# A change to a kernel

A Trainium2 kernel in Tile for eight cores. Each change is traced through the code before it is run; then its result is given, and at the end why.

## The inputs

From the reference program:

~~~python
kernel_name = 'mk_decoder_postln_d1_seqx_r4_97d4a1'
~~~

The reference program's inputs, by name, type and shape, before any split over the cores:

~~~text
x: bfloat16 [32, 128, 1024]
ctx_4096: bfloat16 [32, 128, 1024]
L0_attn_wq: bfloat16 [1024, 1024]
L0_attn_wk: bfloat16 [256, 1024]
L0_attn_wv: bfloat16 [256, 1024]
L0_attn_wo: bfloat16 [1024, 1024]
L0_xattn_weight: bfloat16 [128, 128, 3]
L0_ffn_A: bfloat16 [8, 16, 1024]
L0_ffn_B: bfloat16 [8, 1024, 16]
L0_ffn_Wr: bfloat16 [8, 1024]
L0_ffn_br: bfloat16 [8]
~~~

## The kernel

This version passes the check below.

~~~python
import math
import ml_dtypes
import numpy as np
from concourse import bass, mybir
from concourse.libnrt import PhysicalAddress, logical_to_physical_core_id
from concourse.kernels.custom_comms.operand import get_peer_info
B8 = ("core_a", "core_b", "hbm")
BF = mybir.dt.bfloat16
F32 = mybir.dt.float32
I32 = mybir.dt.int32
ACT = mybir.ActivationFunctionType
ALU = mybir.AluOpType
AX = mybir.AxisListType
ENG = mybir.EngineType
NB = 4
D = 1024
LN_EPS = 1e-5
COS_EPS = 1e-8
SCALE = 1.0 / math.sqrt(32.0)
HUGE = 3e38
SAFE = 1e18
G_BUFS = 14
def input_shard_spec():
    return {"x": (B8, None, None), "ctx_4096": (B8, None, None)}
def phys_of(logical):
    return PhysicalAddress.from_phys(logical_to_physical_core_id(logical))
def host_tables():
    ident = np.eye(128, dtype=np.float32)
    rot = np.zeros((128, 128), np.float32)
    for h in range(4):
        for d in range(16):
            rot[h * 32 + d, h * 32 + d + 16] = -1.0
            rot[h * 32 + d + 16, h * 32 + d] = 1.0
    up = np.arange(128)[None, :] >= np.arange(128)[:, None]
    mask_qk = np.where(up.T, HUGE, -HUGE).astype(np.float32)
    onehot = np.zeros((128, 64), np.float32)
    onehot[:, 31] = 1.0
    ones = np.ones((128, 128), np.float32)
    add_kq = np.where(up, 0.0, -1e30).astype(np.float32)
    bf = np.concatenate([ident, rot.T, rot, add_kq, mask_qk, ones, onehot], axis=1)
    inv = 1.0 / 10000.0 ** (np.arange(0, 32, 2, dtype=np.float32) / 32)
    fr = np.arange(128, dtype=np.float32)[:, None] * inv[None, :]
    emb = np.concatenate([fr, fr], axis=-1).T
    cs = np.concatenate([np.tile(np.cos(emb), (4, 1)), np.tile(np.sin(emb), (4, 1))], axis=1)
    return np.ascontiguousarray(bf.astype(ml_dtypes.bfloat16)), np.ascontiguousarray(cs.astype(np.float32))
def kernel(tc, ins, outs):
    nc = tc.nc
    x, ctx = ins["x"], ins["ctx_4096"]
    wq, wk, wv, wo = (ins["L0_attn_w" + s] for s in "qkvo")
    xw = ins["L0_xattn_weight"]
    fA, fB, fW, fb = (ins["L0_ffn_" + s] for s in ("A", "B", "Wr", "br"))
    out = outs[0]
    nc.scalar.preload_act_table_set("natural_log_exp_and_others")
    bf_np, cs_np = host_tables()
    bf_dram = nc.inline_tensor(bf_np, name="tab_bf")
    cs_dram = nc.inline_tensor(cs_np, name="tab_cs")
    with (
        tc.sbuf_pool(name="keep", bufs=1) as keep,
        tc.sbuf_pool(name="work", bufs=1) as work,
        tc.sbuf_pool(name="tiny", bufs=4) as tiny,
        tc.tile_pool(name="dram", bufs=1, space=bass.MemoryType.DRAM) as dram,
        tc.psum_pool(name="ps", bufs=1) as ps,
    ):
        replay = []
        def small(name):
            return ps.tile([128, 512], F32, tag="ol" if replay else "y", bufs=2 if replay else 4, name=name)
        def smallb(name):
            return ps.tile([128, 8, 128], BF, tag="y", bufs=4, name=name)
        def side(name, dtype=F32):
            return ps.tile([128, 512] if dtype == F32 else [128, 8, 128], dtype, tag="ol", bufs=2, name=name)
        def pair(name):
            t = ps.tile([128, 2, 512], F32, tag="sc", name=name)
            return [t[:, 0, :], t[:, 1, :]]
        gath = dram.tile([NB, 7, 128, D], BF, name="gath")
        wr16 = dram.tile([16, D], BF, name="wr16")
        rnd = dram.tile([NB * D + 1], F32, name="rnd")
        simd = dram.tile([2, NB * D + 4], BF, name="simd")
        x_sb = keep.tile([128, NB, D], BF, name="x_sb")
        xT = keep.tile([128, 8, 512], BF, name="xT")
        wkT = keep.tile([128, 8, 256], BF, name="wkT")
        wvT = keep.tile([128, 8, 256], BF, name="wvT")
        wqT = keep.tile([128, 8, 2, 4, 128], BF, name="wqT")
        woT = keep.tile([128, 2, 4, D], BF, name="woT")
        kT = keep.tile([128, 2, 2, 512], BF, name="kT")
        V = keep.tile([128, NB, 256], BF, name="V")
        t1 = keep.tile([128, 2, 4, 512], BF, name="t1")
        t2 = keep.tile([128, 2, 4, 512], BF, name="t2")
        attnT = keep.tile([128, 2, 4, 512], BF, name="attnT")
        S = keep.tile([128, 3, NB, D], BF, name="S")
        AT = keep.tile([128, 8, 144], BF, name="AT")
        Bt = keep.tile([128, 128, 8], BF, name="Bt")
        Wc = keep.tile([128, 3, 128], BF, name="Wc")
        brow = keep.tile([1, 8], BF, name="brow")
        tb = keep.tile([128, 832], BF, name="tb")
        cs = keep.tile([128, 256], F32, name="cs")
        epsln = keep.tile([128, 1], F32, name="epsln")
        minus_half = keep.tile([128, 1], F32, name="minus_half")
        acc = keep.tile([128, NB, 8], F32, name="acc")
        flag = keep.tile([1, 1], I32, name="flag")
        x1 = [keep.tile([128, D], BF, name=f"x1_{b}") for b in range(NB)]
        x2 = [keep.tile([128, D], BF, name=f"x2_{b}") for b in range(NB)]
        ot = [keep.tile([128, D], BF, name=f"ot_{b}") for b in range(NB)]
        loT = [keep.tile([128, 128], BF, name=f"loT_{b}") for b in range(NB)]
        ident, rotT, rot, add_kq, mask_qk, ones = (tb[:, i * 128:(i + 1) * 128] for i in range(6))
        onehot = tb[:, 768:832]
        cosb = cs[:, 0:128].unsqueeze(1).to_broadcast([128, 4, 128])
        sinb = cs[:, 128:256].unsqueeze(1).to_broadcast([128, 4, 128])
        def v4(ap):
            return ap.rearrange("p (b s) -> p b s", b=4)
        def bsl(b):
            return slice(b * 128, (b + 1) * 128)
        junk = keep.tile([128, 512], BF, name="junk")
        nc.vector.memset(junk[:], 0.0)
        nc.sync.dma_start(out=tb[:, 0:128], in_=bf_dram[:, 0:128])
        for b in range(NB):
            nc.sync.dma_start(out=x_sb[:, b, :], in_=x[b, :, :])
        p = ps.tile([128, 512], F32, tag="ol", bufs=2, name="warm")
        for _ in range(9):
            nc.tensor.matmul(p[:], junk[:, 0:128], junk[:], start=True, stop=True)
        for c in range(2):
            nc.sync.dma_start_transpose(wkT[:, :, bsl(c)], wk[bsl(c), :])
        wq_parts = []
        def load_wq(c):
            for r in range(4):
                t = work.tile([128, D], BF, tag="g", bufs=G_BUFS, name="wqn")
                nc.sync.dma_start_transpose(t[:].rearrange("p (i o) -> p i o", i=8), wq[bsl(c * 4 + r), :])
                wq_parts.append(t)
        nc.sync.dma_start(out=cs[:], in_=cs_dram[:, :])
        nc.sync.dma_start(out=tb[:, 128:832], in_=bf_dram[:, 128:832])
        load_wq(0)
        for c in range(2):
            nc.sync.dma_start_transpose(wvT[:, :, bsl(c)], wv[bsl(c), :])
        e = [work.tile([128, D], BF, tag="g", bufs=G_BUFS, name=f"cx{b}") for b in range(NB)]
        for b in range(NB):
            nc.sync.dma_start(out=e[b][:], in_=ctx[b, :, :])
        load_wq(1)
        for t in range(8):
            nc.sync.dma_start_transpose(woT[:, :, :, bsl(t)].rearrange("p c r o -> p (c r) o"), wo[bsl(t), :])
        xwn = work.tile([128, 128, 3], BF, name="xwn")
        nc.sync.dma_start(out=xwn[:], in_=xw[:, :, :])
        nc.sync.dma_start(out=brow[:], in_=fb[:].unsqueeze(0))
        for i in range(2):
            nc.sync.dma_start(out=wr16[i * 8:(i + 1) * 8, :], in_=fW[:, :])
        bn = work.tile([128, 8, 8, 16], BF, name="bn")
        nc.sync.dma_start(out=bn[:].rearrange("p h o r -> p h (o r)"),
                          in_=fB[:, :, :].rearrange("h (p o) r -> p h (o r)", o=8))
        nc.sync.dma_start_transpose(AT[:, :, 0:128], fA[:, :, :].rearrange("h r d -> (h r) d"))
        nc.sync.dma_start_transpose(AT[:, :, 128:144], wr16[:, :])
        nc.vector.memset(epsln[:], LN_EPS)
        nc.vector.memset(minus_half[:], -0.5)
        for b in range(NB):
            p = smallb("xp")
            for i in range(8):
                nc.tensor.transpose(p[:, i, :], x_sb[:, b, bsl(i)], ident)
            (nc.scalar.copy if b % 2 else nc.vector.tensor_copy)(xT[:, :, bsl(b)], p[:])
        kps = []
        for c in range(2):
            p = small("kp")
            for i in range(8):
                nc.tensor.matmul(p[:], wkT[:, i, bsl(c)], xT[:, i, :], start=(i == 0), stop=(i == 7))
            kc = work.tile([128, 512], BF, tag="kc", bufs=2, name="kc")
            ks = work.tile([128, 512], BF, tag="ks", bufs=2, name="ks")
            nc.vector.tensor_mul(v4(kc[:]), v4(p[:]), cosb)
            nc.vector.tensor_mul(v4(ks[:]), v4(p[:]), sinb)
            kps.append((kc, ks))
        for c in range(2):
            kc, ks = kps[c]
            p1, p2 = small("k1"), small("k2")
            nc.tensor.matmul(p1[:], ident, kc[:], start=True, stop=False)
            nc.tensor.matmul(p1[:], rotT, ks[:], start=False, stop=True)
            nc.scalar.copy(kT[:, 0, c, :], p1[:])
            nc.tensor.matmul(p2[:], rot, kc[:], start=True, stop=False)
            nc.tensor.matmul(p2[:], ident, ks[:], start=False, stop=True)
            nc.scalar.copy(kT[:, 1, c, :], p2[:])
        def v_proj(b):
            p = small("vp")
            for i in range(8):
                nc.tensor.matmul(p[:, 0:256], xT[:, i, bsl(b)], wvT[:, i, :], start=(i == 0), stop=(i == 7))
            nc.scalar.copy(V[:, b, :], p[:, 0:256])
        def keep_warm(n):
            p = ps.tile([128, 512], F32, tag="ol", bufs=2, name="warm")
            for _ in range(n):
                nc.tensor.matmul(p[:], junk[:, 0:128], junk[:], start=True, stop=True)
        def q_proj(c, g):
            p = small("qp")
            for i in range(8):
                nc.tensor.matmul(p[:], wqT[:, i, c, g, :], xT[:, i, :], start=(i == 0), stop=(i == 7))
            nc.vector.tensor_mul(v4(t1[:, c, g, :]), v4(p[:]), cosb)
            nc.vector.tensor_mul(v4(t2[:, c, g, :]), v4(p[:]), sinb)
        def q_perm(c):
            for r in range(4):
                nc.vector.tensor_copy(wqT[:, :, c, :, r * 32:(r + 1) * 32],
                                      wq_parts[c * 4 + r][:].rearrange("p (i g d) -> p i g d", i=8, g=4))
        q_perm(0)
        for g in range(4):
            q_proj(0, g)
        probs = {}
        def att_scores(c, b, h):
            sc = ps.tile([128, 2, 512], F32, tag="sc", name="sc")
            on_pe = c == 1
            if on_pe:
                for j in range(2):
                    nc.tensor.matmul(sc[:, j, :].rearrange("p (g q) -> p g q", g=4), ident,
                                     add_kq.unsqueeze(1).to_broadcast([128, 4, 128]), start=True, stop=False)
            for v, t in ((0, t1), (1, t2)):
                for j in range(2):
                    r = h * 2 + j
                    rs = slice(r * 32, (r + 1) * 32)
                    nc.tensor.matmul(sc[:, j, :].rearrange("p (g q) -> p g q", g=4),
                                     kT[rs, v, c, bsl(b)], t[rs, c, :, bsl(b)],
                                     start=(v == 0 and not on_pe), stop=(v == 1))
            P = work.tile([128, 2, 4, 128], BF, tag="P", bufs=4, name="P")
            Pv = P[:].rearrange("p r g q -> p (r g) q")
            nc.scalar.activation(P[:].rearrange("p r g q -> p r (g q)"), sc[:], ACT.Exp, scale=SCALE,
                                 accum_out=acc[:, b, c * 4 + h:c * 4 + h + 1])
            if not on_pe:
                nc.gpsimd.affine_select(out=Pv, in_=Pv, pattern=[[0, 8], [1, 128]], compare_op=ALU.is_ge,
                                        fill=0.0, base=0, channel_multiplier=-1)
            probs[c, b, h] = P
        def att_values(c, b, h):
            P = probs.pop((c, b, h))
            ol = ps.tile([128, 2, 2, 128], F32, tag="ol", bufs=2, name="ol")
            for u in (1, 0):
                for j in range(2):
                    hv = (c * 4 + h * 2 + j) * 32
                    lhs = ones[:, 0:32] if u else V[:, b, hv:hv + 32]
                    for g in range(4):
                        nc.tensor.matmul(ol[g * 32:(g + 1) * 32, u, j, :], lhs, P[:, j, g, :],
                                         start=True, stop=True)
            lr = work.tile([128, 2, 128], F32, tag="lr", bufs=2, name="lr")
            nc.scalar.activation(lr[:], ol[:, 1], ACT.Ln)
            rr = work.tile([128, 2, 128], F32, tag="rr", bufs=2, name="rr")
            nc.scalar.activation(rr[:], lr[:], ACT.Exp, scale=-1.0, accum_out=acc[:, b, c * 4 + 2 + h:c * 4 + 3 + h])
            nc.vector.tensor_mul(attnT[:, c, h * 2:h * 2 + 2, bsl(b)], ol[:, 0], rr[:])
        def attention_true_max(c, b):
            bs = bsl(b)
            ol = ps.tile([128, 2, 512], F32, tag="sc", name="olm")[:, 0, :]
            for r in range(4):
                rs = slice(r * 32, (r + 1) * 32)
                hv = (c * 4 + r) * 32
                s = side("sm")
                for g in range(4):
                    for v, t in ((0, t1), (1, t2)):
                        nc.tensor.matmul(s[:, bsl(g)], t[rs, c, g, bs], kT[rs, v, c, bs], start=(v == 0), stop=(v == 1))
                sm = work.tile([128, 4, 128], F32, tag="sm", name="sm")
                nc.vector.tensor_tensor(sm[:], v4(s[:]), mask_qk.unsqueeze(1).to_broadcast([128, 4, 128]), ALU.min)
                m = tiny.tile([128, 4], F32, tag="m", name="m")
                nc.vector.tensor_reduce(m[:], sm[:], axis=AX.X, op=ALU.max)
                nm = tiny.tile([128, 4], F32, tag="nmx", name="nmx")
                nc.vector.tensor_scalar(nm[:], m[:], -SCALE, None, ALU.mult)
                pm = work.tile([128, 4, 128], BF, tag="P", bufs=4, name="pm")
                z = tiny.tile([128, 4], F32, tag="zx", name="zx")
                for g in range(4):
                    nc.scalar.activation(pm[:, g, :], sm[:, g, :], ACT.Exp, bias=nm[:, g:g + 1], scale=SCALE,
                                         accum_out=z[:, g:g + 1])
                rz = tiny.tile([128, 4], F32, tag="rzx", name="rzx")
                nc.vector.reciprocal(rz[:], z[:])
                nc.vector.tensor_mul(pm[:], pm[:], rz[:].unsqueeze(2).to_broadcast([128, 4, 128]))
                pt = side("pt", BF)
                for g in range(4):
                    nc.tensor.transpose(pt[:, g, :], pm[:, g, :], ident)
                pts = work.tile([128, 512], BF, tag="ks", bufs=2, name="pts")
                nc.vector.tensor_copy(v4(pts[:]), pt[:, 0:4, :])
                for g in range(4):
                    nc.tensor.matmul(ol[g * 32:(g + 1) * 32, bsl(r)], V[:, b, hv:hv + 32], pts[:, bsl(g)],
                                     start=True, stop=True)
            nc.vector.tensor_copy(attnT[:, c, :, bs], v4(ol))
        live = {}
        def stats(key, h):
            d = live[key]
            if "st" not in d:
                d["st"] = tiny.tile([128, 2, 6], F32, tag="st", name="st")
            nc.vector.bn_stats(d["st"][:, h, :], d["y"][h][:])
        def norm_scale(key):
            d = live[key]
            mv = tiny.tile([128, 2], F32, tag="mv", name="mv")
            nc.vector.bn_aggr(mv[:], d["st"][:])
            lv = tiny.tile([128, 1], F32, tag="lv", name="lv")
            nc.gpsimd.tensor_add(lv[:], mv[:, 1:2], epsln[:])
            rs = tiny.tile([128, 1], F32, tag="rs", name="rs")
            nc.gpsimd.tensor_tensor(rs[:], lv[:], minus_half[:], ALU.pow)
            d["mv"], d["rs"] = mv, rs
        def norm_apply(key, dst):
            d = live.pop(key)
            mv, rs, y = d["mv"], d["rs"], d["y"]
            nb = tiny.tile([128, 1], F32, tag="nb", name="nb")
            nc.vector.tensor_scalar(nb[:], mv[:, 0:1], rs[:], -1.0, ALU.mult, ALU.mult)
            nc.vector.tensor_scalar(dst[:, 0:512], y[0][:], mv[:, 0:1], rs[:], ALU.subtract, ALU.mult)
            nc.scalar.activation(dst[:, 512:1024], y[1][:], ACT.Identity, bias=nb[:], scale=rs[:])
        def stage_a(b, step):
            key = ("A", b)
            if step in "xy":
                h = "xy".index(step)
                d = live.setdefault(key, {"y": []})
                if h == 1:
                    stats(key, 0)
                if len(d["y"]) == h:
                    d["y"].append(small("y1"))
                y = d["y"][h]
                hs = slice(h * 512, (h + 1) * 512)
                nc.tensor.matmul(y[:], ident, x_sb[:, b, hs], start=True, stop=False)
                for i in range(8):
                    nc.tensor.matmul(y[:], attnT[:, i // 4, i % 4, bsl(b)], woT[:, i // 4, i % 4, hs],
                                     start=False, stop=(i == 7))
            elif step == "m":
                stats(key, 1)
                norm_scale(key)
            else:
                norm_apply(key, x1[b])
        def stage_b(b, step):
            key = ("B", b)
            if step == "x":
                if key not in live:
                    y = [small("y2a"), small("y2b")]
                    g = [work.tile([128, D], BF, tag="g", bufs=G_BUFS, name=f"g{k}") for k in range(3)]
                    live[key] = {"y": y, "g": g}
                y, g = live[key]["y"], live[key]["g"]
                nc.vector.tensor_mul(g[1][:], x1[b][:], S[:, 1, b, :])
                for h in range(2):
                    hs = slice(h * 512, (h + 1) * 512)
                    nc.tensor.matmul(y[h][:], ident, x1[b][:, hs], start=True, stop=False)
                for h in range(2):
                    hs = slice(h * 512, (h + 1) * 512)
                    nc.tensor.matmul(y[h][:], Wc[:, 1, :], g[1][:, hs], start=False, stop=False)
                for k in (0, 2):
                    nc.vector.tensor_mul(g[k][:], x1[b][:], S[:, k, b, :])
            elif step == "y":
                y, g = live[key]["y"], live[key]["g"]
                for h in range(2):
                    a0 = 1 if h == 0 else 0
                    a1 = 512 if h == 0 else 511
                    nc.tensor.matmul(y[h][:, a0:512], Wc[:, 0, :], g[0][:, h * 512 + a0 - 1:h * 512 + 511],
                                     start=False, stop=False)
                    nc.tensor.matmul(y[h][:, 0:a1], Wc[:, 2, :], g[2][:, h * 512 + 1:h * 512 + 1 + a1],
                                     start=False, stop=True)
            elif step == "m":
                stats(key, 0)
                stats(key, 1)
                norm_scale(key)
            else:
                norm_apply(key, x2[b])
        def stage_c(b, step):
            key = ("C", b)
            if step == "x":
                p = side("x2p", BF)
                for i in range(8):
                    nc.tensor.transpose(p[:, i, :], x2[b][:, bsl(i)], ident)
                if key not in live:
                    live[key] = work.tile([128, D], BF, tag="g", bufs=G_BUFS, name="x2T")
                x2T = live[key]
                nc.vector.tensor_copy(x2T[:].rearrange("p (i s) -> p i s", i=8), p[:])
            elif step == "y":
                x2T = live[key]
                f = side("f1")
                for i in range(8):
                    nc.tensor.matmul(f[:, 0:136], x2T[:, bsl(i)], AT[:, i, 0:136], start=(i == 0), stop=False)
                nc.tensor.matmul(f[:, 128:136], ones[0:1, :], brow[:], start=False, stop=True)
                nm = tiny.tile([128, 1], F32, tag="nm", name="nm")
                nc.vector.tensor_reduce(nm[:], f[:, 128:136], axis=AX.X, op=ALU.max, negate=True)
                ex = tiny.tile([128, 8], F32, tag="ex", name="ex")
                z = tiny.tile([128, 1], F32, tag="z", name="z")
                nc.scalar.activation(ex[:], f[:, 128:136], ACT.Exp, bias=nm[:], accum_out=z[:])
                live[key] = f, ex, z
            else:
                f, ex, z = live.pop(key)
                rz = tiny.tile([128, 1], F32, tag="rz", name="rz")
                nc.vector.reciprocal(rz[:], z[:])
                sx = tiny.tile([128, 8], F32, tag="sx", name="sx")
                nc.vector.tensor_scalar(sx[:], ex[:], rz[:], 16.0, ALU.mult, ALU.mult)
                lo_ = work.tile([128, 8, 16], BF, tag="lo", bufs=2, name="lo")
                nc.vector.tensor_mul(lo_[:], f[:, 0:128].rearrange("p (h r) -> p h r", h=8),
                                     sx[:].unsqueeze(2).to_broadcast([128, 8, 16]))
                p = side("lop", BF)
                nc.tensor.transpose(p[:, 0, :], lo_[:].rearrange("p h r -> p (h r)"), ident)
                nc.vector.tensor_copy(loT[b][:], p[:, 0, :])
        def stage_e(b, step):
            key = ("E", b)
            if step == "x":
                if key not in live:
                    live[key] = {"y": [small("y3a"), small("y3b")] if b == NB - 1 else pair("y3")}
                y = live[key]["y"]
                for h in range(2):
                    hs = slice(h * 512, (h + 1) * 512)
                    nc.tensor.matmul(y[h][:], ident, x2[b][:, hs], start=True, stop=False)
                for h in range(2):
                    hs = slice(h * 512, (h + 1) * 512)
                    nc.tensor.matmul(y[h][:], loT[b][:], Bt[:].rearrange("p a b -> p (a b)")[:, hs],
                                     start=False, stop=True)
            elif step == "m":
                stats(key, 0)
                stats(key, 1)
                norm_scale(key)
            else:
                norm_apply(key, ot[b])
        def guard():
            lm = tiny.tile([128, 1], F32, tag="lm", name="lm")
            nc.vector.tensor_reduce(lm[:], acc[:], axis=AX.XY, op=ALU.max)
            bad = tiny.tile([128, 1], BF, tag="bad", name="bad")
            nc.vector.tensor_scalar(bad[:], lm[:], SAFE, None, ALU.is_gt)
            pf = ps.tile([128, 512], F32, tag="ol", bufs=2, name="pf")
            nc.tensor.matmul(pf[0:1, 0:1], ones[:, 0:1], bad[:], start=True, stop=True)
            nc.vector.tensor_copy(flag[:], pf[0:1, 0:1])
        prods = []
        def products(b):
            e2 = work.tile([128, D], BF, tag="g", bufs=G_BUFS, name="e2")
            ed = work.tile([128, D], BF, tag="g", bufs=G_BUFS, name="ed")
            prods.append((e2, ed))
            nc.scalar.activation(e2[:], e[b][:], ACT.Square)
            nc.vector.memset(ed[:, 0:1], 0.0)
            nc.vector.tensor_mul(ed[:, 1:D], e[b][:, 1:D], e[b][:, 0:D - 1])
        sims = {}
        def column_sums():
            pss = sims["pss"] = small("pss")
            for j in range(2):
                for q in range(8):
                    for b in range(NB):
                        nc.tensor.matmul(pss[b * 32:(b + 1) * 32, j * 128:(j + 1) * 128], onehot[:, 31 - q:63 - q],
                                         prods[b][j][:, bsl(q)], start=(q == 0 and j == 0), stop=(q == 7),
                                         skip_group_check=True)
        def similarities():
            pss = sims["pss"]
            ss = work.tile([128, 256], F32, name="ss")
            nc.vector.tensor_copy(ss[:], pss[:, 0:256])
            lg = work.tile([128, 128], F32, name="lg")
            nc.vector.tensor_scalar(lg[:], ss[:, 0:128], COS_EPS * COS_EPS, None, ALU.max)
            nc.scalar.activation(lg[:], lg[:], ACT.Ln)
            rn = work.tile([128, 128], F32, name="rn")
            nc.scalar.activation(rn[:], lg[:], ACT.Exp, scale=-0.5)
            rns = work.tile([128, 128], F32, name="rns")
            nc.gpsimd.memset(rns[:], 0.0)
            zz = work.tile([1, 2], F32, name="zz")
            nc.gpsimd.memset(zz[:], 0.0)
            zb = work.tile([1, 8], BF, name="zb")
            nc.gpsimd.memset(zb[:], 0.0)
            nc.sync.dma_start(out=rnd[0:1].unsqueeze(0), in_=zz[:, 0:1])
            nc.sync.dma_start(out=simd[:, 0:1].rearrange("j o -> o j"), in_=zb[:, 0:2])
            nc.sync.dma_start(out=simd[:, NB * D + 1:NB * D + 4].unsqueeze(0),
                              in_=zb[:, 0:6].rearrange("o (j f) -> o j f", j=2))
            def flat(t, off, b):
                return t[off + b * D:off + (b + 1) * D].rearrange("(q t) -> q t", t=128)
            for b in range(NB):
                nc.sync.dma_start(out=flat(rnd, 1, b), in_=rn[b * 32:b * 32 + 8, :])
            for b in range(NB):
                nc.sync.dma_start(out=rns[b * 32:b * 32 + 8, :], in_=flat(rnd, 0, b))
            sim = work.tile([128, 2, 128], BF, name="sim")
            tmp = work.tile([128, 2, 128], F32, name="tmp")
            nc.gpsimd.tensor_mul(tmp[:, 1, :], ss[:, 0:128], rn[:])
            nc.gpsimd.tensor_mul(sim[:, 1, :], tmp[:, 1, :], rn[:])
            nc.gpsimd.tensor_mul(tmp[:, 0, :], ss[:, 128:256], rn[:])
            nc.gpsimd.tensor_mul(sim[:, 0, :], tmp[:, 0, :], rns[:])
            for b in range(NB):
                nc.sync.dma_start(out=simd[:, 1 + b * D:1 + (b + 1) * D].rearrange("j (q t) -> q j t", t=128),
                                  in_=sim[b * 32:b * 32 + 8])
            for k in (1, 0, 2):
                lo = 0
                for j in range(3):
                    hi = next((c for c in range(128) if (3 * c + k) // 128 > j), 128)
                    off = 2 - k + (1 if j == 2 else 0)
                    src = simd[j % 2, off:off + NB * D]
                    nc.sync.dma_start(out=S[lo:hi, k, :, :].rearrange("p b f -> p (b f)"),
                                      in_=src.partition_broadcast(hi - lo))
                    lo = hi
        def small_weights():
            bn2 = work.tile([128, 8, 8, 16], BF, name="bn2")
            nc.vector.tensor_copy(bn2[:], bn[:].rearrange("p h o r -> p o h r"))
            p = smallb("bp")
            for i in range(8):
                nc.tensor.transpose(p[:, i, :], bn2[:, i].rearrange("p h r -> p (h r)"), ident)
            nc.scalar.copy(Bt[:].rearrange("p a b -> p b a"), p[:])
            p = smallb("xwp")
            for k in range(3):
                nc.tensor.transpose(p[:, k, :], xwn[:, :, k], ident)
            nc.scalar.copy(Wc[:], p[:, 0:3, :])
        done = []
        def run(text):
            for t in text.split():
                done.append(t)
                kind, n = t[0], int(t[1])
                if kind in "SP":
                    (att_scores if kind == "S" else att_values)(n, int(t[2]), "ab".index(t[3]))
                elif kind in "ABCE":
                    {"A": stage_a, "B": stage_b, "C": stage_c, "E": stage_e}[kind](n, t[2])
                elif kind == "Q":
                    q_proj(1, n)
                elif kind == "Y":
                    column_sums()
                elif kind == "G":
                    guard()
                elif kind == "T":
                    similarities()
                elif kind == "W":
                    small_weights()
                elif kind == "V":
                    v_proj(n)
                elif kind == "H":
                    tc.mark_branch_hint_location("row_max", "LikelyTaken")
                elif kind == "J":
                    keep_warm(n)
        q_perm(1)
        for b in range(NB):
            products(b)
        with tc.collective(replica_groups=[list(range(8))], shared_outs=[gath[:]], sems=4) as cc:
            def finish(b):
                for arm in tc.SwitchCoreId(engines=[ENG.Pool, ENG.SP], n=128):
                    r = arm.logical % 8
                    if r == 0:
                        if b == 0:
                            cc.wait_entry_barrier(synchronizes=[gath[:]])
                        ov = out[:, :, :].rearrange("(r b) p f -> b r p f", b=NB)
                        nc.sync.dma_start(out=ov[b, 0], in_=ot[b][:])
                        inc = 0
                        for q in range(1, 8):
                            peer = get_peer_info(phys_of(arm.logical + q), arm.pa)
                            inc += peer.peer_dma_mask.bit_count()
                        cc.wait_inc(cc.sems[b], inc, acquire=[gath[:]])
                        nc.sync.dma_start(out=ov[b, 1:8], in_=gath[b])
                    else:
                        peer = get_peer_info(arm.pa, phys_of(arm.logical - r))
                        cc.remote_dma(gath[b, r - 1], ot[b][:], remote_sem=cc.sems[b],
                                      pid=peer.peer_pid, routing_id=peer.peer_routing_id,
                                      dma_engine_mask=peer.peer_dma_mask)
            def check_sums():
                fv = nc.values_load(flag[0:1, 0:1], min_val=0, max_val=128)
                with tc.If(fv > 0, preferred_fallthrough_block=True, label="row_max"):
                    for b in range(NB):
                        for c in range(2):
                            attention_true_max(c, b)
                    replay.append(True)
                    run(" ".join(sorted((t for t in done if t[0] in "ABCE"), key=lambda t: (t[1], t[0]))))
                    replay.pop()
            with tc.manual_schedule(engines={ENG.PE, ENG.Activation, ENG.DVE}):
                run("S00a V0 V1 P00a S00b V2 V3 P00b S01a Q0 P01a S01b Q1 P01b Y0 T0 S02a Q2 P02a S02b Q3 P02b "
                    "S10a W0 P10a S10b J3 P10b S11a J2 A0x P11a S11b A0y P11b S03a A1x A0m P03a S03b A0n A1y P03b "
                    "S12a B0x A1m P12a S12b B0y A1n P12b S13a A2x B0m P13a S13b B0n A2y P13b B1x C0x A2m B1y C0y G0 "
                    "A2n C0z A3x B1m H0 E0x B1n B2x A3y E0m C1x B2y E0n")
                check_sums()
                finish(0)
                run("A3m C1y B2m A3n C1z B3x B2n E1x C2x B3y E1m C2y B3m E1n")
                finish(1)
                run("C2z B3n E2x C3x E2m C3y E2n C3z")
                finish(2)
                run("E3x E3m E3n")
                finish(3)
~~~

## The check

Each version is built for the chip and then run in the instruction-level simulator with its race detector on. The run must end, and the outputs must be finite and agree with the reference within bounds. A version can fail by a data race, a semaphore race, a deadlock, NaN or inf, wrong values, a read of memory that it has not written, or a refusal by the build. The simulator fills memory that was never written with NaN and refuses most reads of bytes that still belong to an earlier tile. Tile gives a tile its slot at its first write; tiles of one tag take their slots in the order in which the code first writes them, while other ready work may be reordered; a deadlock over slots is found when the kernel is built. The race detector takes semaphore waits and drains, with what follows from them, as order. Queue order serves between TensorE's matmuls and transposes, except in the row-tile case below; on another engine it does not order a compute instruction's write after an earlier compute instruction's read, whatever the distance. It also counts as data races, when nothing orders them, two engines on one PSUM bank and 32-partition quadrant, reads included; two matmuls from different row tiles of one tiling mode into one bank and quadrant; and two Pool instructions in which different Q7 cores both read or both write the same 16 partitions, the cores being counted from each operand's start partition. A wait on an engine's compute instruction covers its earlier compute instructions. Most reads of SBUF or PSUM bytes last written under another tensor's name are refused, padding included.

## Change 1, to the kernel above

~~~diff
--- before.py
+++ after.py
@@ -71,7 +71,7 @@
         def pair(name):
             t = ps.tile([128, 2, 512], F32, tag="sc", name=name)
             return [t[:, 0, :], t[:, 1, :]]
-        gath = dram.tile([NB, 7, 128, D], BF, name="gath")
+        gath = [dram.tile([7, 128, D], BF, name=f"gath{b}") for b in range(NB)]
         wr16 = dram.tile([16, D], BF, name="wr16")
         rnd = dram.tile([NB * D + 1], F32, name="rnd")
         simd = dram.tile([2, NB * D + 4], BF, name="simd")
@@ -93,10 +93,9 @@
         brow = keep.tile([1, 8], BF, name="brow")
         tb = keep.tile([128, 832], BF, name="tb")
         cs = keep.tile([128, 256], F32, name="cs")
-        epsln = keep.tile([128, 1], F32, name="epsln")
         minus_half = keep.tile([128, 1], F32, name="minus_half")
         acc = keep.tile([128, NB, 8], F32, name="acc")
-        flag = keep.tile([1, 1], I32, name="flag")
+        flags = [keep.tile([1, 1], I32, name=f"flag{g}") for g in range(2)]
         x1 = [keep.tile([128, D], BF, name=f"x1_{b}") for b in range(NB)]
         x2 = [keep.tile([128, D], BF, name=f"x2_{b}") for b in range(NB)]
         ot = [keep.tile([128, D], BF, name=f"ot_{b}") for b in range(NB)]
@@ -111,6 +110,7 @@
             return slice(b * 128, (b + 1) * 128)
         junk = keep.tile([128, 512], BF, name="junk")
         nc.vector.memset(junk[:], 0.0)
+        nc.vector.memset(minus_half[:], -0.5)
         nc.sync.dma_start(out=tb[:, 0:128], in_=bf_dram[:, 0:128])
         for b in range(NB):
             nc.sync.dma_start(out=x_sb[:, b, :], in_=x[b, :, :])
@@ -146,8 +146,6 @@
                           in_=fB[:, :, :].rearrange("h (p o) r -> p h (o r)", o=8))
         nc.sync.dma_start_transpose(AT[:, :, 0:128], fA[:, :, :].rearrange("h r d -> (h r) d"))
         nc.sync.dma_start_transpose(AT[:, :, 128:144], wr16[:, :])
-        nc.vector.memset(epsln[:], LN_EPS)
-        nc.vector.memset(minus_half[:], -0.5)
         for b in range(NB):
             p = smallb("xp")
             for i in range(8):
@@ -275,9 +273,9 @@
             d = live[key]
             mv = tiny.tile([128, 2], F32, tag="mv", name="mv")
             nc.vector.bn_aggr(mv[:], d["st"][:])
+            rs = tiny.tile([128, 1], F32, tag="rs", name="rs")
             lv = tiny.tile([128, 1], F32, tag="lv", name="lv")
-            nc.gpsimd.tensor_add(lv[:], mv[:, 1:2], epsln[:])
-            rs = tiny.tile([128, 1], F32, tag="rs", name="rs")
+            nc.vector.tensor_scalar(lv[:], mv[:, 1:2], LN_EPS, None, ALU.add)
             nc.gpsimd.tensor_tensor(rs[:], lv[:], minus_half[:], ALU.pow)
             d["mv"], d["rs"] = mv, rs
         def norm_apply(key, dst):
@@ -392,14 +390,15 @@
                 norm_scale(key)
             else:
                 norm_apply(key, ot[b])
-        def guard():
+        def guard(group):
+            n = NB // 2
             lm = tiny.tile([128, 1], F32, tag="lm", name="lm")
-            nc.vector.tensor_reduce(lm[:], acc[:], axis=AX.XY, op=ALU.max)
+            nc.vector.tensor_reduce(lm[:], acc[:, group * n:(group + 1) * n, :], axis=AX.XY, op=ALU.max)
             bad = tiny.tile([128, 1], BF, tag="bad", name="bad")
             nc.vector.tensor_scalar(bad[:], lm[:], SAFE, None, ALU.is_gt)
             pf = ps.tile([128, 512], F32, tag="ol", bufs=2, name="pf")
             nc.tensor.matmul(pf[0:1, 0:1], ones[:, 0:1], bad[:], start=True, stop=True)
-            nc.vector.tensor_copy(flag[:], pf[0:1, 0:1])
+            nc.vector.tensor_copy(flags[group][:], pf[0:1, 0:1])
         prods = []
         def products(b):
             e2 = work.tile([128, D], BF, tag="g", bufs=G_BUFS, name="e2")
@@ -485,7 +484,7 @@
                 elif kind == "Y":
                     column_sums()
                 elif kind == "G":
-                    guard()
+                    guard(n)
                 elif kind == "T":
                     similarities()
                 elif kind == "W":
@@ -493,51 +492,53 @@
                 elif kind == "V":
                     v_proj(n)
                 elif kind == "H":
-                    tc.mark_branch_hint_location("row_max", "LikelyTaken")
+                    tc.mark_branch_hint_location(f"row_max{n}", "LikelyTaken")
                 elif kind == "J":
                     keep_warm(n)
         q_perm(1)
         for b in range(NB):
             products(b)
-        with tc.collective(replica_groups=[list(range(8))], shared_outs=[gath[:]], sems=4) as cc:
+        with tc.collective(replica_groups=[list(range(8))], shared_outs=[t[:] for t in gath], sems=4) as cc:
             def finish(b):
                 for arm in tc.SwitchCoreId(engines=[ENG.Pool, ENG.SP], n=128):
                     r = arm.logical % 8
                     if r == 0:
                         if b == 0:
-                            cc.wait_entry_barrier(synchronizes=[gath[:]])
+                            cc.wait_entry_barrier(synchronizes=[t[:] for t in gath])
                         ov = out[:, :, :].rearrange("(r b) p f -> b r p f", b=NB)
                         nc.sync.dma_start(out=ov[b, 0], in_=ot[b][:])
                         inc = 0
                         for q in range(1, 8):
                             peer = get_peer_info(phys_of(arm.logical + q), arm.pa)
                             inc += peer.peer_dma_mask.bit_count()
-                        cc.wait_inc(cc.sems[b], inc, acquire=[gath[:]])
-                        nc.sync.dma_start(out=ov[b, 1:8], in_=gath[b])
+                        cc.wait_inc(cc.sems[b], inc, acquire=[gath[b][:]])
+                        nc.sync.dma_start(out=ov[b, 1:8], in_=gath[b][:])
                     else:
                         peer = get_peer_info(arm.pa, phys_of(arm.logical - r))
-                        cc.remote_dma(gath[b, r - 1], ot[b][:], remote_sem=cc.sems[b],
+                        cc.remote_dma(gath[b][r - 1], ot[b][:], remote_sem=cc.sems[b],
                                       pid=peer.peer_pid, routing_id=peer.peer_routing_id,
                                       dma_engine_mask=peer.peer_dma_mask)
-            def check_sums():
-                fv = nc.values_load(flag[0:1, 0:1], min_val=0, max_val=128)
-                with tc.If(fv > 0, preferred_fallthrough_block=True, label="row_max"):
-                    for b in range(NB):
+            def check_sums(group):
+                fv = nc.values_load(flags[group][0:1, 0:1], min_val=0, max_val=128)
+                with tc.If(fv > 0, preferred_fallthrough_block=True, label=f"row_max{group}"):
+                    batches = range(group * NB // 2, (group + 1) * NB // 2)
+                    for b in batches:
                         for c in range(2):
                             attention_true_max(c, b)
                     replay.append(True)
-                    run(" ".join(sorted((t for t in done if t[0] in "ABCE"), key=lambda t: (t[1], t[0]))))
+                    run(" ".join(sorted((t for t in done if t[0] in "ABCE" and int(t[1]) in batches), key=lambda t: (t[1], t[0]))))
                     replay.pop()
             with tc.manual_schedule(engines={ENG.PE, ENG.Activation, ENG.DVE}):
-                run("S00a V0 V1 P00a S00b V2 V3 P00b S01a Q0 P01a S01b Q1 P01b Y0 T0 S02a Q2 P02a S02b Q3 P02b "
-                    "S10a W0 P10a S10b J3 P10b S11a J2 A0x P11a S11b A0y P11b S03a A1x A0m P03a S03b A0n A1y P03b "
-                    "S12a B0x A1m P12a S12b B0y A1n P12b S13a A2x B0m P13a S13b B0n A2y P13b B1x C0x A2m B1y C0y G0 "
-                    "A2n C0z A3x B1m H0 E0x B1n B2x A3y E0m C1x B2y E0n")
-                check_sums()
+                run("S00a V0 V1 P00a S00b V2 V3 P00b Y0 S01a T0 Q0 P01a S01b Q1 P01b S02a Q2 P02a S02b Q3 P02b "
+                    "S10a W0 P10a S10b J3 P10b S11a J1 A0x P11a S11b A0y P11b S03a A0m A1x P03a S03b A0n A1y P03b "
+                    "S12a B0x A1m B0y P12a S12b A1n B0m J2 P12b S13a A2x B0n B1x P13a C0x A2y S13b B1y C0y A2m P13b C0z G0 B1m E0x A2n "
+                    "A3x H0 E0m B1n B2x A3y E0n")
+                check_sums(0)
                 finish(0)
-                run("A3m C1y B2m A3n C1z B3x B2n E1x C2x B3y E1m C2y B3m E1n")
+                run("C1x B2y C1y B2m G1 C1z E1x A3m B2n A3n H1 E1m C2x B3x C2y E1n B3y C2z")
+                check_sums(1)
                 finish(1)
-                run("C2z B3n E2x C3x E2m C3y E2n C3z")
+                run("E2x B3m E2m B3n E2n")
                 finish(2)
-                run("E3x E3m E3n")
+                run("C3x C3y C3z E3x E3m E3n")
                 finish(3)
~~~

### Trace

1. Hunks in order.
   - `gath` becomes four DRAM tiles `[7,128,1024]`.
   - `epsln` goes and `flag` becomes `flags[0..1]`.
   - The `minus_half` memset moves up on Vector.
   - `norm_scale` computes `lv` on Vector with an immediate, and the `rs` tile() call moves.
   - `guard(group)` reduces two batches of `acc` into `flags[group]`.
   - `G` and `H` pass `n`.
   - The collective, `finish` and the acquire list take per-batch tiles.
   - `check_sums(group)` runs twice, with labels `row_max0/1` and batches {0,1} and {2,3}.
   - The schedule strings change, touching tags `y` (4 banks), `ol` (2) and `sc` (one two-bank tile), and tag `g` (14 slots).

2. `gath`. Do four tiles in a `bufs=1` pool collide? They do not: each is a separate DRAM tile with its own name. Total bytes are unchanged. A sender writes `gath[b][r - 1]`, shape [128,1024], from `ot[b][:]`, same shape. The receiver reads `gath[b][:]`, [7,128,1024], into `ov[b, 1:8]`, [7,128,1024]. For b=3, r=7 the index is 6, in range.

3. Is the read of `gath[b]` ordered after the arrivals? `cc.wait_inc(cc.sems[b], inc, acquire=[gath[b][:]])` names exactly the tile the next DMA reads, and semaphore b still counts only batch b's seven senders. `wait_entry_barrier(synchronizes=[t[:] for t in gath])` at b=0 covers all four tiles, and `shared_outs` lists all four. No semaphore gains a second waiter or a new incrementer.

4. `norm_scale`. `nc.vector.tensor_scalar(lv[:], mv[:, 1:2], LN_EPS, None, ALU.add)` is fp32 SBUF to SBUF with an immediate, legal on Vector. It reads what `bn_aggr` just wrote on the same engine. The Trainium skill warns that the Vector drain does not make such a read safe without a semaphore; here both are Tile instructions on a tracked tile, so the wait is generated. Pool's `pow` then reads `lv` (Vector) and `minus_half` (Vector memset, written before any use). `epsln` had one reader, now gone. `rs` and `lv` have separate tags, so the swapped tile() calls change nothing.

5. Guard columns. `acc[:, b, c*4+h]` and `acc[:, b, c*4+2+h]` for c,h in {0,1} give columns 0,1,4,5 and 2,3,6,7, so all eight are written per batch. G0 comes after P11b and all other S and P tokens of b=0,1; G1 in run two comes after P13b. Both slices are fully written before the reduce. `flags[0]` is written at G0 before `check_sums(0)`, `flags[1]` at G1 before `check_sums(1)`.

6. Early Y0/T0. `column_sums` needs all `prods`. Tag `g`: 4+4+4 = 12 tiles, then prods pair 0 takes 13 and 14; pairs 1 and 2 take the four `wqn` slots freed by `q_perm(0)`, pair 3 slots freed by `q_perm(1)`. Both perms precede `products` in the code. `pss` takes one `y` slot, released by the `ss` copy in T0 before Q0. The `S` DMAs finish before B0x by tracked dependency.

7. `y` slots, by hand.
   - A0x 1, A1x and A0y make 3, A0n returns to 1, A1y 2.
   - B0x makes 4, A1n 2, A2x 3, B0n 1, B1x 3, A2y 4.
   - A2n 2, A3x 3, B1n 1, B2x 3, A3y 4.
   - Run two: B2n 2, A3n 0, B3x 2.
   - After the second If: B3n 0, then E3x 2.

   Never more than four, and every release stands earlier in the code than the write that needs it. No engine order can turn this into a cycle.

8. `ol` slots. Around C0: P13a and C0x's `x2p` are two; both are released by Vector operations preceding C0y. `f` takes one, P13b the other, and its multiply precedes C0z's `lop`. Then `pf`. Run two: C1x released, C1y `f`, G1 `pf` (two), `pf` copied to `flags[1]` before C1z writes `lop`. C2x, C2y, C2z behave alike. `sc`: S13b's exp precedes E0x; E0n precedes E1x, E1n precedes E2x. At each If both `sc` and `ol` are free for `attention_true_max`.

9. Data order. A0x needs P10b and P00b; A1x follows P11b; A2x follows P12b; A3x follows P13b. B0x follows A0n; B1x follows A1n; B2x follows A2n; B3x follows A3n. C0x follows B0n, C1x B1n, C2x B2n, C3x B3n. E0x follows C0z and W0; E1x follows C1z, E2x C2z, E3x C3z. All hold.

10. Replay of group 0. `done` holds A0, B0, C0, E0 and A1, B1 complete, with C1 and E1 absent, so `x2[1]` is recomputed before C1x reads it. All group 0 keys are popped, so fresh `ol` tiles are made: A uses two, B two, C two, within the limit. Does B2's accumulation, opened by B2x and closed by B2y after the If, get its bits cleared? The Trainium skill says a `first_mm` clears bits over its own bank; replay writes only `ol` and `sc` banks, and B2 keeps its `y` banks. It survives.

11. Replay of group 1. Group 0's replay appended only batch 0 and 1 tokens, filtered out here. A2, B2, C2 and A3 are rebuilt; `live["B",3]` still exists, so B3x reuses its `y` and `g` tiles, restarting with `start=True`, then B3y. Its stats (B3m) come after the If, so they see the final sums. `loT[2]` and `x2[2]` are rewritten before E2x. `ot[1]` is not touched, and E2/E3 are not yet done, so no stale output reaches `finish`.

12. Pool and SP. `finish(0)` may hold core 0 in `wait_inc` before If 1; senders wait on nothing from core 0's later work, so there is no cross-core circle. The labels are distinct, and H0 and H1 each precede their own If.

13. Weighing: no fault found. The riskiest new access is B2's PSUM sum kept open across the first If, closed by the `small` line that sends replay to tag `ol`. Next is the per-tile acquire, closed by `acquire=[gath[b][:]]`. What remains is builder behaviour with two branches. The forecast is a pass.

Verdict before the run: it passes the check (chance of passing: 84 in 100).

### Result

The version deadlocked.

~~~text
concourse.bass_interp.DeadlockException: Deadlock detected!
Tile st_1928 (needed by I-1349, BassTileConditionalBlock from kernel.py::523) is waiting for a slot of tag 'st' (without tag= or offset=, a tile's tag is its name) of pool 'tiny' (bufs=4); only 1 of that tag's slots is held (by st_1319), but this control-flow block can't start until as many are free as its body uses.
If the tiles on a line above must be live at the same time, raise bufs= for their tag or give some of them another tag.
Core 0, ins I-2095, BassTileSwitchBlock from kernel.py::503 deadlocked waiting for instruction I-2032, InstActivation from kernel.py::287 to complete in instruction I-2095
Core 0, ins I-2095, BassTileSwitchBlock from kernel.py::503 deadlocked waiting for instruction I-2031, InstTensorScalarPtr from kernel.py::286 to complete in instruction I-2095
Core 0, ins I-2273, InstMatmult from kernel.py::345 deadlocked waiting for instruction I-2093, InstTensorScalarPtr from kernel.py::286 to complete in instruction I-2273
Core 0, ins I-2273, InstMatmult from kernel.py::345 deadlocked waiting for instruction I-2073, InstMatmult from kernel.py::319 to start in instruction I-2273
Core 0, ins I-2273, InstMatmult from kernel.py::345 deadlocked waiting for instruction I-1349, BassTileConditionalBlock from kernel.py::523 to start in instruction I-2273
Core 0, ins I-2274, InstMatmult from kernel.py::345 deadlocked waiting for instruction I-2093, InstTensorScalarPtr from kernel.py::286 to complete in instruction I-2274
Core 0, ins I-2274, InstMatmult from kernel.py::345 deadlocked waiting for instruction I-2273, InstMatmult from kernel.py::345 to start in instruction I-2274
Core 0, ins I-2274, InstMatmult from kernel.py::345 deadlocked waiting for instruction I-2073, InstMatmult from kernel.py::319 to start in instruction I-2274
Core 0, ins I-2275, InstMatmult from kernel.py::3
~~~

## Trying a fix

The message says that the block I-1349 cannot start: `st_1928`, a tile of its body, lacks a slot while `st_1319` holds one. `A3y` calls `stats(key, 0)`, which first writes batch 3's `st`; `A3m` reads it last, after `check_sums(0)`. The replay makes five `st` tiles (A0, B0, E0, A1, B1), enough to use all four slots, so at most three are free. I-2095 and the three I-2273 lines only wait behind I-1349; the I-2275 line is cut. Before the change the body replayed A3 and touched its held tile, which likely left that slot out of its demand; the filter `int(t[1]) in batches` removed that. With four slots and a body that does not use the held tile, no `st` may be held at the If. `A3m` alone moved up would hold `mv` and `rs`; moving `A3y` down holds nothing. At the second If no `st` is held.

~~~diff
--- before.py
+++ after.py
@@ -533,8 +533,8 @@
                     "S10a W0 P10a S10b J3 P10b S11a J1 A0x P11a S11b A0y P11b S03a A0m A1x P03a S03b A0n A1y P03b "
                     "S12a B0x A1m B0y P12a S12b A1n B0m J2 P12b S13a A2x B0n B1x P13a C0x A2y S13b B1y C0y A2m P13b C0z G0 B1m E0x A2n "
-                    "A3x H0 E0m B1n B2x A3y E0n")
+                    "A3x H0 E0m B1n B2x E0n")
                 check_sums(0)
                 finish(0)
-                run("C1x B2y C1y B2m G1 C1z E1x A3m B2n A3n H1 E1m C2x B3x C2y E1n B3y C2z")
+                run("A3y C1x B2y C1y B2m G1 C1z E1x A3m B2n A3n H1 E1m C2x B3x C2y E1n B3y C2z")
                 check_sums(1)
                 finish(1)
~~~

With `A3y` after the first If, every `st` written before it has been read by its `bn_aggr`, so all four slots come free. Tag `y` holds three banks across the If, A3's first and B2's two, and `A3y` takes the fourth; `B2n` and `A3n` empty them before `B3x`. Tags `mv`, `rs`, `ol` and `sc` are free at both Ifs, and `g` has room beside B2's three tiles. The remaining risk is a second fault in the split replay, such as B2's open sum. Chance of passing: 85 in 100.

The patched version passed the check.

The run confirms that the build now orders every instruction and that the check passes; the patched version was not run on a chip. The patch cures the fault for the check: no `st` tile stays open across the first If. It gives up the chance for A3y's matmuls to stand before that If, and keeps the split guard. Moving `A3m` and `A3n` together up before `check_sums(0)` is another place to mend, untested here.

## Why change 1 failed

The deciding rule is in the message: a control-flow block "can't start until as many are free as its body uses". With the engine order fixed by `manual_schedule`, as here, a tile that is written before the block and last read after it keeps its slot throughout, so, if the body does not use that tile, the body's demand has to fit in the other slots.

The earlier kernel also kept A3's `st` open over its If. Its body replayed A3x and A3y and so used the held tile itself; that this was its protection is likely, and no message shows it.

On a chip. The build stops while the instructions are being ordered, so no program exists and nothing reaches a chip.

The trace in hindsight. No step counted the slots of pool `tiny`; step 4 only named its tags `rs` and `lv`. Step 1 listed the tags `y`, `ol`, `sc` and `g`, and step 8 looked at `sc` and `ol` alone at each If. Step 10 named the replayed stages of group 0 but counted only `ol`. A count of those that call `stats`, set beside the place of A3y and A3m around the block, would have shown the shortage.

Step 12 was wrong that "`finish(0)` may hold core 0 in `wait_inc`": by default that call executes nothing and holds no engine; later uses of `gath[b]` wait. Step 13's "builder behaviour with two branches" left the deciding count undone.

To carry over. When a conditional body is split or its replay list filtered, count for every tag, small SBUF ones included, the tiles the body first writes and the tiles left open across the block whose last reader follows it; where the body uses none of the tiles left open, the free slots must cover the body's use, which never exceeds the tag's own slots: the patched body still writes five `st` tiles and passes with four slots free.
